# A change to a kernel

A Trainium2 kernel in Tile for eight cores. Each change is traced through the code before it is run; then its result is given, and at the end why.

## The inputs

From the reference program:

~~~python
kernel_name = 'mk_prb_d1_jaxref_r4_53ed4b'
~~~

The reference program's inputs, by name, type and shape, before any split over the cores:

~~~text
L0_attn_x: bfloat16 [4, 2048, 256]
L0_attn_w_in: bfloat16 [768, 256]
L0_attn_b_in: bfloat16 [768]
L0_attn_w_out: bfloat16 [256, 256]
L0_attn_b_out: bfloat16 [256]
L0_ffn_router_w: bfloat16 [32, 256]
L0_ffn_router_b: bfloat16 [32]
L0_ffn_weights1: bfloat16 [32, 256, 64]
L0_ffn_bias1: bfloat16 [32, 64]
L0_ffn_weights2: bfloat16 [32, 64, 256]
L0_ffn_bias2: bfloat16 [32, 256]
~~~

## The kernel

This version passes the check below. Lines that stand in the diff are not repeated here, as marked.

~~~python
import numpy as np
from concourse import mybir, bass
from concourse.libnrt import get_dma_mask_from_physical, PhysicalAddress, logical_to_physical_core_id
BF = mybir.dt.bfloat16
F16 = mybir.dt.float16
F32 = mybir.dt.float32
U16 = mybir.dt.uint16
I32 = mybir.dt.int32
ET = mybir.EngineType
OP = mybir.AluOpType
AF = mybir.ActivationFunctionType
AX = mybir.AxisListType
# ... lines 13 to 34 stand in the diff
def _bf16_bits(a):
    u = np.ascontiguousarray(a, dtype=np.float32).view(np.uint32)
    return ((u + 0x7FFF + ((u >> 16) & 1)) >> 16).astype(np.uint16)
def _f16_bits(a):
    return np.ascontiguousarray(a, dtype=np.float16).view(np.uint16)
def _consts():
    p = np.arange(128)[:, None]
    q = np.arange(128)[None, :]
    one = np.ones((128, 1))
    parts = [
# ... lines 45 to 56 stand in the diff
    for name, a, dt in parts:
        off[name] = (n, a.shape[1], dt)
        cols.append(a)
        n += a.shape[1]
    return np.concatenate(cols, axis=1), off
def kernel(tc, ins, outs):
    nc = tc.nc
    out = outs[0]
    x = ins["L0_attn_x"]
    xv = x[:, :, :].rearrange("a n c -> (a n) c").rearrange("(s p j) c -> s p j c", p=128, j=4)
    outv = out[:, :, :].rearrange("b (s p j) c -> (b s) p j c", p=128, j=4).rearrange("(q t) p j c -> q t p j c", t=2)
    carr, coff = _consts()
# ... lines 69 to 77 stand in the diff
        cstA = pool.tile([128, nA], U16, name="cstA")
        cstB = pool.tile([128, carr.shape[1] - nA], U16, name="cstB")
        ones = pool.tile([128, 128], BF, name="ones")
        def K(name):
            o, n, dt = coff[name]
            return (cstA[:, o:o + n] if o < nA else cstB[:, o - nA:o - nA + n]).bitcast(dt)
        def bank(dt=F32, tag="m"):
            return pp.tile([128, 512 if dt is F32 else 1024], dt, tag=tag, name=tag, bufs=1 if tag == "w" else 7)
        ident = K("ident")
        wr = pool.tile([32, 256], BF, name="wr")
        rb = pool.tile([128, 32], BF, name="rb")
        win = pool.tile([128, 6, 256], BF, name="win")
        wout = pool.tile([128, 2, 256], BF, name="wout")
        w1 = pool.tile([128, 32, 128], BF, name="w1")
        w2 = pool.tile([128, 16, 256], BF, name="w2")
        b1 = pool.tile([16, 128], BF, name="b1")
        selb = pool.tile([16, 16 * C], U16, name="selb")
        b2b = pool.tile([128, 4, 256], BF, name="b2b")
        bin_ = pool.tile([128, 768], BF, name="bin")
        bo = pool.tile([128, 256], BF, name="bo")
        gate = pool.tile([128, 128], BF, name="gate")
        epst = pool.tile([128, 1], F32, name="epst")
        dum = pool.tile([128, 1], F32, name="dum")
        xT = pool.tile([128, 2, 2, 512], BF, name="xT")
        xn = pool.tile([128, 2, 4, 256], BF, name="xn")
        S2 = range(2)
        xnT = [pool.tile([128, 512, 2], BF, name=f"xnT{s}") for s in S2]
        xs = [[pool.tile([128, NS // 2, 2], BF, name=f"xs{s}{h}") for h in S2] for s in S2]
        ys = [pool.tile([128, NS + 4, 2], BF, name=f"ys{s}") for s in S2]
        yt = [pool.tile([128, 516, 2], BF, name=f"yt{s}") for s in S2]
        h = [pool.tile([128, 16, C], BF, name=f"h{s}") for s in S2]
        idxd = [pool.tile([128, NS // 16], U16, name=f"idxd{s}") for s in S2]
        idxc = [pool.tile([128, 33], U16, name=f"idxc{s}") for s in S2]
        ohT = [pool.tile([128, 128], BF, name=f"ohT{s}") for s in S2]
        mv = [pool.tile([128, 4, 2], F32, name=f"mv{s}") for s in S2]
        lnv = [pool.tile([128, 4], F32, name=f"lnv{s}") for s in S2]
        rstd = [pool.tile([128, 4], F32, name=f"rstd{s}") for s in S2]
        std = [pool.tile([128, 4], F32, name=f"std{s}") for s in S2]
        st = [pool.tile([128, 4, 6], F32, name=f"st{s}") for s in S2]
        ta = [pool.tile([128, 4, 32], F32, name=f"ta{s}") for s in S2]
        tb = [pool.tile([128, 4, 32], F32, name=f"tb{s}") for s in S2]
        z = [pool.tile([128, 4, 32], F32, name=f"z{s}") for s in S2]
        oha = pool.tile([128, 2, 4, 32], BF, name="oha")
        oh = [oha[:, s] for s in S2]
        cnt = pool.tile([128, 8], F32, name="cnt")
        xz = [pool.tile([128, 4, 32], F32, name=f"xz{s}") for s in S2]
        oht = [pool.tile([128, 4, 32], F16, name=f"oht{s}") for s in S2]
        q48 = [pool.tile([128, 4, 48], F16, name=f"q48{s}") for s in S2]
        i16s = [pool.tile([16, NS // 16], F16, name=f"i16s{s}") for s in S2]
        cs = [pool.tile([128, 4, 8], F16, name=f"cs{s}") for s in S2]
# ... lines 128 to 138 stand in the diff
        wq = pool.tile([128, 2, 16, 32], BF, name="wq")
        wk = pool.tile([128, 2, 16, 32], BF, name="wk")
        wv = pool.tile([128, 2, 256], BF, name="wv")
        woT = pool.tile([128, 2, 256], BF, name="woT")
        bqp = pool.tile([128, 16, 32], BF, name="bqp")
        xa0 = pool.tile([128, 2, 256], F32, name="xa0")
# ... lines 145 to 152 stand in the diff
        obT = [pool.tile([128, 2, 128], BF, name=f"obT{s}") for s in S2]
        def loads():
# ... lines 155 to 177 stand in the diff
            nc.sync.dma_start(out=w2[:, 8:16], in_=w2d_[:, 8:16])
            for j in range(4):
                nc.sync.dma_start(out=b2b[32 * j:32 * j + 32, j, :], in_=ins["L0_ffn_bias2"][:, :])
            nc.sync.dma_start(out=wout[:], in_=ins["L0_attn_w_out"][:, :].rearrange("(i p) c -> p i c", p=128))
        def memsets():
# ... lines 183 to 192 stand in the diff
        b3 = lambda a: a.unsqueeze(2).broadcast_to(sh)
# ... lines 194 to 199 stand in the diff
                return f
            return put
        def tr4(key, src):
            B[key] = bank(BF)
            for j in range(4):
                nc.tensor.transpose(B[key][:, 128 * j:128 * j + 128], src(j), ident)
        @op("wrt")
        def _():
            B["wr"] = bank(BF)
            for k in S2:
                nc.tensor.transpose(B["wr"][:, 32 * k:32 * k + 32], wr[:, k::2], ident[0:32, 0:32])
        @op("wrc")
        def _():
            nc.scalar.copy(wrT[:], B["wr"][:, 0:64].rearrange("p (k e) -> p k e", k=2))
        @op("sum")
        def _():
            B["sum"] = bank()
            for k in S2:
                nc.tensor.matmul(B["sum"][:, 0:32], lhsT=ones[:], rhs=wrT[:, k, :], start=(k == 0), stop=(k == 1))
        @op("sumc")
        def _():
            nc.scalar.copy(sb_[:], B["sum"][:, 0:32])
        def bn(s, j):
            nc.vector.bn_stats(out=st[s][:, j, :], in_=xt[:, s, j, :])
        def ag(s):
# ... lines 225 to 236 stand in the diff
            for j in range(4):
# ... lines 238 to 262 stand in the diff
            nc.tensor.matmul(rp[s][:, 0:128], lhsT=K("tri"), rhs=oh[s].rearrange("p j e -> p (j e)"), start=True, stop=False)
            for j in range(3):
                nc.tensor.matmul(rp[s][:, 32 * (j + 1):128], lhsT=ones[:], rhs=oh[s][:, j:j + 1, :].broadcast_to([128, 3 - j, 32]), start=False, stop=(j == 2))
        def r_rm(s):
# ... lines 267 to 272 stand in the diff
        def idx_mm(s):
            p1[s] = bank()
            for r in range(3):
                for j in range(4):
                    nc.tensor.matmul(p1[s][0:16, 32 * r:32 * r + 32], lhsT=q48[s][:, j, 16 * r:16 * r + 16], rhs=oht[s][:, j, :], start=(j == 0), stop=(j == 3))
        def r_i16(s):
            nc.vector.tensor_scalar(out=i16s[s][:], in0=p1[s][0:16, 0:NS // 16], scalar1=511.0, scalar2=None, op0=OP.min)
        def rep_mm(s):
# ... lines 281 to 294 stand in the diff
            nc.tensor.matmul(ipc[s][:, 0:32], lhsT=K("m16"), rhs=cs[s][:].rearrange("p j a -> p (j a)"), start=True, stop=True)
        def r_idxc(s):
            nc.vector.tensor_scalar(out=idxc[s][:, 0:32], in0=ipc[s][:, 0:32], scalar1=float(NS - 1), scalar2=0.0, op0=OP.min, op1=OP.max)
        def oh_tr(s):
# ... lines 299 to 314 stand in the diff
        def f2(s, b, hf):
            yp = B["y", s, b, hf] = [bank(), bank()]
# ... lines 317 to 347 stand in the diff
        w2d = pool.tile([128, 256], BF, name="w2d")
        ohTd = pool.tile([128, 128], BF, name="ohTd")
        sel1 = pool.tile([16, 1], BF, name="sel1")
        sel2 = pool.tile([32, 2], BF, name="sel2")
# ... lines 352 to 358 stand in the diff
                for s in S2:
                    TT(out=ta[s][:], in0=z[s][:], in1=b3(mx[s][:]), op=OP.is_equal)
                    TT(out=ta[s][:], in0=ta[s][:], in1=b2_(K("desc")), op=OP.mult)
                    nc.vector.tensor_reduce(out=kd[s][:], in_=ta[s][:], axis=AX.X, op=OP.max)
                    TT(out=ohv[s][:], in0=b2_(K("desc")), in1=b3(kd[s][:]), op=OP.is_equal)
                    nc.tensor.transpose(pt[:, 0:128], ohv[s][:].rearrange("p j e -> p (j e)"), ident)
                    nc.vector.tensor_copy(ohTd[:], pt[:, 0:128])
                    nc.vector.memset(ohT[s][:], 0.0)
                    for j in range(4):
# ... lines 368 to 374 stand in the diff
                        nc.vector.tensor_copy(sel1[:], ident[0:16, bass.ds(q, 1)])
                        nc.vector.tensor_copy(sel2[:], ident[0:32, bass.ds(2 * q, 2)])
                        nc.tensor.matmul(hp[:], lhsT=b1[:], rhs=sel1[:].broadcast_to([16, 512]), start=True, stop=False)
                        for par in S2:
                            for k in S2:
                                nc.tensor.matmul(hp[64 * par:64 * par + 64, :], lhsT=w1d[:, par, 64 * k:64 * k + 64], rhs=xnT[s][:, :, k], start=False, stop=False)
                        for par in S2:
                            nc.tensor.matmul(hp[64 * par:64 * par + 64, :], lhsT=sel2[:, par:par + 1].broadcast_to([32, 64]), rhs=nohT[s][:], start=False, stop=True)
                        nc.scalar.activation(hd[:], hp[:], AF.Relu)
# ... lines 384 to 390 stand in the diff
            for _ in range(n):
                nc.tensor.matmul(wt[:], lhsT=ones[:], rhs=ones[:].unsqueeze(1).broadcast_to([128, 4, 128]), start=True, stop=True)
        @op("bqp")
        def _():
            nc.scalar.mul(bqp[0:1, :, 0:16], bin_[0:1, 0:256].rearrange("p (h d) -> p h d", d=16), 0.25)
        def pw(k):
            pb = B["pw", k] = bank(BF)
            for i in range(6):
                nc.tensor.transpose(pb[:, 128 * i:128 * i + 128], win[:, i, k::2], ident)
        def pwe(k, i):
            src = B["pw", k][:, 256 * i:256 * i + 256]
            if i == 2:
                nc.scalar.copy(wv[:, k, :], src)
            else:
                src = src.rearrange("p (h d) -> p h d", d=16)
                if i == 0:
                    nc.scalar.mul(wq[:, k, :, 0:16], src, 0.25)
                else:
                    nc.scalar.copy(wk[:, k, :, 0:16], src)
        @op("po")
        def _():
            pb = B["po"] = bank(BF)
            for k in S2:
                for i in S2:
# ... lines 415 to 478 stand in the diff
            TT(out=ob[s][:], in0=B["o", s][:, 0:272].rearrange("p (h d) -> p h d", d=17)[:, :, 0:16], in1=rs[s][:].unsqueeze(2).broadcast_to([128, 16, 16]), op=OP.mult)
        def ot_mm(s):
            pb = B["ot", s] = bank(BF)
# ... lines 482 to 553 stand in the diff
~~~

## The check

Each version is built for the chip and then run in the instruction-level simulator with its race detector on. The run must end, and the outputs must be finite and agree with the reference within bounds. A version can fail by a data race, a semaphore race, a deadlock, NaN or inf, wrong values, a read of memory that it has not written, or a refusal by the build. The simulator fills memory that was never written with NaN and refuses most reads of bytes that still belong to an earlier tile. Tile gives a tile its slot at its first write; tiles of one tag take their slots in the order in which the code first writes them, while other ready work may be reordered; a deadlock over slots is found when the kernel is built.

## Change 1, to the kernel above

~~~diff
--- before.py
+++ after.py
@@ -13,22 +13,25 @@
 C = 48
 E = 32
 NS = E * C
+NT = 1024
 NEG = -1.0e9
 BIG = 1.0e30
-YENG = ["aaaaadad", "dadadaaa"]
+ENG = dict(zip("adg", ("xev01 xev00 xev10 xev11 ohtc0 xnev00 xnev01 ohtc1 idxd0 ve0 xnev11 ye0011 ye0000 ye0111 ye0100 ye0101 qe1 ye1000 ye1001 ye1010 ye1011 ye1111 ye1110 ye1100 mte0 ve1 ote0 ote1", "xn02 z0 xn01 xn03 xn00 sl0 cs0 xn12 xn13 xn10 sl1 xnev10 cs1 qe0 idxd1 ye0010 ye0001 ye0110 ye1101 poe mte1", "ta0 tb0 ta1 tb1 z1 dd0 oht0 oht1 dd1 xn11")))
+ENG = {n: k for k, v in ENG.items() for n in v.split()}
+STORES = "o02 o01 o03 r02 r01 r03 o11 o12 o13 r11 r12 o00 r13 o10 r00 r10"
 ORDER = """
-w4 bn00 bn01 wrt xtr00 wrc bn02 xtr01 xev00 sum bn03 gate xev01 xtr11 ag0 xtr10 bn12 sumc std0 lg0
-bn10 xev11 tb0 xev10 ta0 pw0 rstd0 tu0 pw1 xn02 pwe01 lg1 w3 z0 pwe00 mx0 pwe10 xn01 bqp oh0 pwe11
-bn11 rank0 pwe02 xn00 ohtr0 w2 pwe12 rm0 ohtc0 xn03 rk0 oht0 xntr00 q480 xntr01 xnev00 bn13 idx0 w2
-dd0 xnev01 ag1 i160 ta1 std1 rep0 kd0 km0 expt tb1 idxd0 qm0 tu1 bs0 g00 rstd1 z1 xn10 vm0 w1 mx1
-qe0 oh1 xn13 g01 ve0 f100 oht1 xn12 xn11 rank1 sl0 dd1 ohtr1 rl00 xntr10 rm1 xntr11 ohtc1 rk1 xnev10
-f2000 q481 f2001 xnev11 ke0 idx1 ye0010 f101 i161 ye0011 flc ye0000 rep1 km1 idxd1 rl01 kd1 fls cs0
-g10 ye0001 flm bs1 f2010 sl1 ovf ye0100 ye0101 icm0 f2011 sm01 idxc0 cs1 ye0110 ye0111 g11 sm00 mx02
-c0 qm1 mx03 mx00 f110 qe1 mx01 icm1 f111 rl10 idxc1 ke1 mt0 f2100 rl11 fn02 ye1001 ye1000 fn03 fn01
-mte0 out02 f2111 out01 f2101 ye1110 out03 f2110 ye1010 ye1111 sm11 X0 ye1101 ye1100 ye1011 sm10 mx12
-c1 pm01 mx13 mx10 mx11 pm00 ex02 ex03 fn11 ex00 mt1 fn12 out11 fn13 mte1 out12 ex01 po pm11 out13
-poe X1 pm10 ex13 ex12 pv0 ex11 vm1 w2 ex10 orc0 onm0 ve1 ot0 pv1 ote0 pr0 w1 orc1 onm1 pra0 ot1 ote1
-fn00 pr1 w2 out00 pra1 X2 fn10 out10 X3
+w4 bn00 bn01 bn03 wrt xtr01 bn02 wrc xtr00 xev01 gate sum w1 ag0 sumc xtr10 bn12 std0 xtr11 w3 bn11
+xev00 bn10 bn13 xev10 ta0 lg0 rstd0 ag1 pw0 tb0 xev11 tu0 pw1 xn02 ta1 pwe01 z0 lg1 w4 std1 xn01 mx0
+pwe00 tu1 tb1 pwe11 oh0 pwe02 xn03 z1 rank0 xn00 pwe10 ohtr0 dd0 rm0 ohtc0 xntr00 mx1 pwe12 oht0 rk0
+xntr01 w1 oh1 xnev00 q480 rank1 oht1 kd0 xnev01 cn rstd1 idx0 dd1 sl0 cm bqp ca ohtr1 vm0 xn11 i160
+ohtc1 flm kd1 rep0 cs0 qm0 xn12 idxd0 rm1 ve0 xn13 g00 rk1 km0 xn10 q481 xntr11 idx1 xnev11 ovf ke0
+g01 xntr10 i161 sl1 f100 xnev10 cs1 qe0 rep1 f101 rl00 idxd1 g10 icm1 f2001 rl01 idxc1 f2000 ye0011
+ye0010 icm0 f2011 ye0000 idxc0 km1 g11 ye0001 ye0111 ye0110 sm0 ke1 f2010 mx03 qm1 ye0100 mx01
+ye0101 f110 qe1 mx02 c0 mx00 sm1 rl10 f2100 mx13 f111 ye1000 mx11 ye1001 f2101 mx10 rl11 fn02 fn01
+ye1010 out02 f2111 ye1011 out01 fn03 ye1111 X02 f2110 out03 X01 mt0 ye1110 ye1101 ye1100 X03 fn00
+vm1 mte0 out00 c1 po mx12 ve1 pm0 poe mt1 w2 ex00 ex03 mte1 ex02 fn11 pm1 out11 ex01 X11 pv00 pv01
+ex10 fn12 fn13 out12 ex13 pv02 pv10 pv03 out13 fn10 w1 ex11 X12 orc0 X13 onm0 ex12 pv11 pv13 out10
+ot0 pv12 w1 ote0 orc1 onm1 pr0 ot1 w2 pra0 ote1 X00 pr1 pra1 X10
 """
 def input_shard_spec():
     return {"L0_attn_x": (("core_a", "core_b"), "hbm", None)}
@@ -45,12 +48,15 @@
         ("ident", _bf16_bits(p == q), BF),
         ("tri", _bf16_bits(p < q), BF),
         ("desc", _f16_bits(one * (32 - np.arange(32))[None, :]), F16),
+        ("e48", _f16_bits(one * (48 * np.arange(32))[None, :]), F16),
         ("i48", _f16_bits(one * np.arange(48)[None, :]), F16),
         ("tok", _f16_bits(p + 128 * np.arange(4)[None, :]), F16),
         ("m16", _f16_bits(p % 16 == q % 16), F16),
         ("a8", _f16_bits(p // 16 == np.arange(8)[None, :]), F16),
-        ("mask", _bf16_bits(np.where(q <= p, 0.0, NEG)), BF),
-        ("maskT", _bf16_bits(np.where(p <= q, 0.0, NEG)), BF),
+        ("mask", _bf16_bits(np.where(q <= p % 32, 0.0, NEG)[:, 0:32]), BF),
+        ("maskT", _bf16_bits(np.where(p % 32 <= q, 0.0, NEG)[:, 0:32]), BF),
+        ("qcon", _bf16_bits(np.where(p == 0, 1.0, (p < 4) & (q // 32 < p))), BF),
+        ("kcon", _bf16_bits(np.where(p % 32 == 16, 1.0, np.where((p % 32 > 16) & (p % 32 < 20) & (p % 32 - 16 == q // 32), NEG, 0.0))), BF),
     ]
     off, cols = {}, []
     n = 0
@@ -69,9 +75,11 @@
     cdram = nc.inline_tensor(carr, name="consts47")
     selq = _bf16_bits(np.arange(16)[:, None] == (np.arange(16 * C)[None, :] // C))
     sdram = nc.inline_tensor(selq, name="selq47")
+    crow = np.arange(512)[None, :] % 32
+    qrows = nc.inline_tensor(_bf16_bits(crow == 17 + np.arange(3)[:, None]), name="qrows47")
     TT = nc.vector.tensor_tensor
     with tc.sbuf_pool(name="sb", bufs=1) as pool, tc.psum_pool(name="ps", bufs=1) as pp:
-        every = pool.tile([128, 7, 2, 1024], BF, name="every")
+        every = [[pool.tile([128, 7, 256], BF, name=f"every{s}{j}") for j in range(4)] for s in range(2)]
         xt = pool.tile([128, 2, 4, 256], BF, name="xt")
         res = pool.tile([128, 2, 4, 256], BF, name="res")
         nA = coff["mask"][0]
@@ -128,11 +136,7 @@
         mx = [pool.tile([128, 4], F32, name=f"mx{s}") for s in S2]
         kd = [pool.tile([128, 4], F32, name=f"kd{s}") for s in S2]
         rk = [pool.tile([128, 2, 4], F32, name=f"rk") ][0]
-        bs = [pool.tile([128, 4], F32, name=f"bs{s}") for s in S2]
-        sa = [pool.tile([128, 4], F32, name=f"sa{s}") for s in S2]
-        sb2 = [pool.tile([128, 4], F32, name=f"sb2{s}") for s in S2]
         si = [pool.tile([128, 4], F32, name=f"si{s}") for s in S2]
-        ov = pool.tile([128, 8], BF, name="ov")
         flag = pool.tile([128, 1], I32, name="flag")
         wrT = pool.tile([128, 2, 32], BF, name="wrT")
         sb_ = pool.tile([128, 32], F32, name="sbc")
@@ -145,8 +149,8 @@
         qT = [pool.tile([128, 4, 128], BF, name=f"qT{s}") for s in S2]
         kT = [pool.tile([128, 4, 128], BF, name=f"kT{s}") for s in S2]
         va = [pool.tile([128, 16, 17], BF, name=f"va{s}") for s in S2]
-        nm = [pool.tile([128, 128], BF, name=f"nm{s}") for s in S2]
-        mT = [pool.tile([128, 128], BF, name=f"mT{s}") for s in S2]
+        nm = [pool.tile([128, 4, 128], BF, name=f"nm{s}") for s in S2]
+        qm = [pool.tile([128, 4, 128], BF, name=f"qm{s}") for s in S2]
         pe = [pool.tile([128, 16, 128], BF, name=f"pe{s}") for s in S2]
         rs = [pool.tile([128, 16], F32, name=f"rs{s}") for s in S2]
         ob = [pool.tile([128, 16, 16], BF, name=f"ob{s}") for s in S2]
@@ -155,23 +159,26 @@
             w1v = w1[:].rearrange("p e (k h) -> p e k h", k=2)
             w1d_ = ins["L0_ffn_weights1"][:, :, :].rearrange("e (p k) h -> p e k h", k=2)
             w2d_ = ins["L0_ffn_weights2"][:, :, :].rearrange("(q r) h c -> (r h) q c", r=2)
-            nc.sync.dma_start(out=xt[:, 0], in_=xv[0])
+            nc.sync.dma_start(out=xt[:, 0, 0:2], in_=xv[0][:, 0:2])
+            nc.sync.dma_start(out=xt[:, 0, 2:4], in_=xv[0][:, 2:4])
+            nc.vector.memset(bqp[:].bitcast(F32), 0.0)
+            nc.vector.memset(bin_[:].bitcast(F32)[:, 256:384], 0.0)
             nc.scalar.dma_start(out=cstA[:], in_=cdram[:, 0:nA])
-            nc.sync.dma_start(out=wr[:], in_=ins["L0_ffn_router_w"][:, :])
+            nc.scalar.dma_start(out=wr[:], in_=ins["L0_ffn_router_w"][:, :])
             nc.scalar.dma_start(out=rb[:], in_=ins["L0_ffn_router_b"][:].partition_broadcast(128))
             nc.sync.dma_start(out=xt[:, 1], in_=xv[1])
+            nc.sync.dma_start(out=cstB[:], in_=cdram[:, nA:])
+            nc.sync.dma_start(out=bqp[1:4].bitcast(U16), in_=qrows[:, :].rearrange("r (h d) -> r h d", d=32))
+            nc.sync.dma_start(out=bin_[0:1, :], in_=ins["L0_attn_b_in"][:].unsqueeze(0))
             nc.gpsimd.memset(epst[:], 1e-5)
             nc.gpsimd.memset(ones[:], 1.0)
-            nc.scalar.activation(dum[:], epst[:], AF.Sqrt)
+            nc.scalar.preload_act_table_set("natural_log_exp_and_others")
             nc.scalar.dma_start(out=win[:], in_=ins["L0_attn_w_in"][:, :].rearrange("(i p) c -> p i c", p=128))
-            nc.scalar.dma_start(out=cstB[:], in_=cdram[:, nA:])
             nc.sync.dma_start(out=w1v[:, 0:16], in_=w1d_[:, 0:16])
-            nc.gpsimd.memset(bin_[:].bitcast(F32)[:, 256:384], 0.0)
-            nc.gpsimd.memset(bo[:].bitcast(F32), 0.0)
-            nc.gpsimd.dma_start(out=bin_[0:1, :], in_=ins["L0_attn_b_in"][:].unsqueeze(0))
-            nc.gpsimd.dma_start(out=bo[0:1, :], in_=ins["L0_attn_b_out"][:].unsqueeze(0))
             nc.gpsimd.dma_start(out=b1[:], in_=ins["L0_ffn_bias1"][:, :].rearrange("(q r) h -> q (r h)", r=2))
             nc.gpsimd.dma_start(out=selb[:], in_=sdram[:, :])
+            nc.gpsimd.memset(bo[:].bitcast(F32), 0.0)
+            nc.gpsimd.dma_start(out=bo[0:1, :], in_=ins["L0_attn_b_out"][:].unsqueeze(0))
             nc.gpsimd.memset(b2b[:].bitcast(F32), 0.0)
             nc.sync.dma_start(out=w2[:, 0:8], in_=w2d_[:, 0:8])
             nc.sync.dma_start(out=w1v[:, 16:32], in_=w1d_[:, 16:32])
@@ -183,10 +190,9 @@
             f = lambda ap: nc.gpsimd.memset(ap, 0.0)
             f(wq[:].bitcast(F32)[:, :, :, 8:16])
             f(wk[:].bitcast(F32)[:, :, :, 8:16])
-            f(bqp[:].bitcast(F32))
             for s in S2:
                 nc.gpsimd.memset(idxc[s][:, 32:33], 0)
-                f(nm[s][:].bitcast(F32)[:, 8:64])
+                f(nm[s][:].bitcast(F32))
                 f(ys[s][:].bitcast(F32)[:, NS:NS + 4, 0])
                 nc.gpsimd.memset(va[s][:, :, 16:17], 1.0)
         sh = [128, 4, 32]
@@ -194,6 +200,13 @@
         b2_ = lambda a: a.unsqueeze(1).broadcast_to(sh)
         ops = {}
         B = {}
+        def V(n):
+            return nc.gpsimd if ENG.get(n) == "g" else nc.vector
+        def copy(n, out, in_):
+            if ENG.get(n) == "d":
+                nc.vector.tensor_copy(out, in_)
+            else:
+                nc.scalar.copy(out, in_)
         def op(name):
             def put(f):
                 ops[name] = f
@@ -225,12 +238,10 @@
             for j in range(4):
                 nc.vector.bn_aggr(out=mv[s][:, j, :], in_=st[s][:, j, :])
         def stds(s):
-            nc.scalar.activation(std[s][:], mv[s][:, :, 1], AF.Sqrt, bias=epst[:])
+            nc.scalar.activation(lnv[s][:], mv[s][:, :, 1], AF.Ln, bias=epst[:])
+            nc.scalar.activation(std[s][:], lnv[s][:], AF.Exp, scale=0.5)
         def r_rstd(s):
             nc.vector.reciprocal(rstd[s][:], std[s][:])
-        @op("expt")
-        def _():
-            nc.scalar.activation(dum[:], epst[:], AF.Exp)
         lg = {}
         def logits(s):
             lg[s] = bank()
@@ -238,25 +249,19 @@
                 for k in S2:
                     nc.tensor.matmul(lg[s][:, 32 * j:32 * j + 32], lhsT=xT[:, k, s, 128 * j:128 * j + 128], rhs=wrT[:, k, :], start=(k == 0), stop=(k == 1))
         def r_ta(s):
-            TT(out=ta[s][:], in0=b2_(sb_[:]), in1=b3(mv[s][:, :, 0]), op=OP.mult)
+            V(f"ta{s}").tensor_tensor(out=ta[s][:], in0=b2_(sb_[:]), in1=b3(mv[s][:, :, 0]), op=OP.mult)
         def r_tb(s):
-            TT(out=tb[s][:], in0=b2_(rb[:]), in1=b3(std[s][:]), op=OP.mult)
+            V(f"tb{s}").tensor_tensor(out=tb[s][:], in0=b2_(rb[:]), in1=b3(std[s][:]), op=OP.mult)
         def r_tu(s):
-            TT(out=tb[s][:], in0=tb[s][:], in1=ta[s][:], op=OP.subtract)
+            TT(out=ta[s][:], in0=lg[s][:, 0:128].rearrange("p (j e) -> p j e", j=4), in1=ta[s][:], op=OP.subtract)
         def r_z(s):
-            TT(out=z[s][:], in0=lg[s][:, 0:128].rearrange("p (j e) -> p j e", j=4), in1=tb[s][:], op=OP.add)
+            V(f"z{s}").tensor_tensor(out=z[s][:], in0=ta[s][:], in1=tb[s][:], op=OP.add)
         def r_mx(s):
             nc.vector.tensor_reduce(out=mx[s][:], in_=z[s][:], axis=AX.X, op=OP.max)
         def r_oh(s):
             TT(out=oh[s], in0=z[s][:], in1=b3(mx[s][:]), op=OP.is_equal)
-        def r_dd(s):
-            TT(out=ta[s][:], in0=oh[s], in1=b2_(K("desc")), op=OP.mult)
-        def r_kd(s):
-            nc.vector.tensor_reduce(out=kd[s][:], in_=ta[s][:], axis=AX.X, op=OP.max)
         def r_oht(s):
-            TT(out=oht[s][:], in0=oh[s], in1=b3(K("tok")), op=OP.mult)
-        def r_bs(s):
-            nc.vector.tensor_scalar(out=bs[s][:], in0=kd[s][:], scalar1=float(-C), scalar2=float(NS), op0=OP.mult, op1=OP.add)
+            V(f"oht{s}").tensor_tensor(out=oht[s][:], in0=oh[s], in1=b3(K("tok")), op=OP.mult)
         rp = {}
         def rank_mm(s):
             rp[s] = bank()
@@ -267,6 +272,12 @@
             TT(out=xz[s][:], in0=oh[s], in1=rp[s][:, 0:128].rearrange("p (j e) -> p j e", j=4), op=OP.mult)
         def r_rk(s):
             nc.vector.tensor_reduce(out=rk[:, s, :], in_=xz[s][:], axis=AX.X, op=OP.add)
+        def r_dd(s):
+            V(f"dd{s}").tensor_tensor(out=ta[s][:], in0=oh[s], in1=b2_(K("e48")), op=OP.mult)
+        def r_kd(s):
+            nc.vector.tensor_reduce(out=kd[s][:], in_=ta[s][:], axis=AX.X, op=OP.add)
+        def r_slot(s):
+            V(f"sl{s}").tensor_tensor(out=si[s][:], in0=rk[:, s, :], in1=kd[s][:], op=OP.add)
         def r_q48(s):
             TT(out=q48[s][:], in0=K("i48").unsqueeze(1).broadcast_to([128, 4, 48]), in1=rk[:, s, :].unsqueeze(2).broadcast_to([128, 4, 48]), op=OP.is_equal)
         ip, p1 = {}, {}
@@ -281,14 +292,12 @@
             ip[s] = bank()
             nc.tensor.matmul(ip[s][:, 0:NS // 16], lhsT=K("m16")[0:16, :], rhs=i16s[s][:], start=True, stop=True)
         def r_idx(s):
-            nc.vector.tensor_copy(idxd[s][:].rearrange("p (e r) -> p r e", r=3), ip[s][:, 0:NS // 16].rearrange("p (r e) -> p r e", r=3))
+            copy(f"idxd{s}", idxd[s][:].rearrange("p (e r) -> p r e", r=3), ip[s][:, 0:NS // 16].rearrange("p (r e) -> p r e", r=3))
         def gather(s, hf):
             h2 = NS // 2
             nc.gpsimd.indirect_copy(xs[s][hf][:].bitcast(F32)[:, :, 0], xnT[s][:].bitcast(F32)[:, :, 0], idxd[s][:, h2 // 16 * hf:h2 // 16 * (hf + 1)], i_know_this_is_slow=True)
-        def r_slot(s):
-            TT(out=si[s][:], in0=rk[:, s, :], in1=bs[s][:], op=OP.add)
         def r_cs(s):
-            TT(out=cs[s][:], in0=K("a8").unsqueeze(1).broadcast_to([128, 4, 8]), in1=si[s][:].unsqueeze(2).broadcast_to([128, 4, 8]), op=OP.mult)
+            V(f"cs{s}").tensor_tensor(out=cs[s][:], in0=K("a8").unsqueeze(1).broadcast_to([128, 4, 8]), in1=si[s][:].unsqueeze(2).broadcast_to([128, 4, 8]), op=OP.mult)
         ipc = {}
         def idxc_mm(s):
             ipc[s] = bank()
@@ -299,16 +308,16 @@
             B["oh", s] = bank(BF)
             nc.tensor.transpose(B["oh", s][:, 0:128], oh[s].rearrange("p j e -> p (j e)"), ident)
         def oh_tc(s):
-            nc.scalar.copy(ohT[s][:], B["oh", s][:, 0:128])
-        def r_xn(s, j, e=None):
-            (e or nc.vector).tensor_scalar(out=xn[:, s, j, :], in0=xt[:, s, j, :], scalar1=mv[s][:, j, 0:1], scalar2=rstd[s][:, j:j + 1], op0=OP.subtract, op1=OP.mult)
+            copy(f"ohtc{s}", ohT[s][:], B["oh", s][:, 0:128])
+        def r_xn(s, j):
+            V(f"xn{s}{j}").tensor_scalar(out=xn[:, s, j, :], in0=xt[:, s, j, :], scalar1=mv[s][:, j, 0:1], scalar2=rstd[s][:, j:j + 1], op0=OP.subtract, op1=OP.mult)
         def f1(s, b):
             hp = B["h", s, b] = bank()
             nc.tensor.matmul(hp[:, 0:8 * C], lhsT=b1[:], rhs=selb[:, 8 * C * b:8 * C * b + 8 * C].bitcast(BF), start=True, stop=False)
             for o in range(8):
-                for par in S2:
-                    e = 16 * b + 2 * o + par
-                    for k in S2:
+                for k in S2:
+                    for par in S2:
+                        e = 16 * b + 2 * o + par
                         nc.tensor.matmul(hp[64 * par:64 * par + 64, o * C:o * C + C], lhsT=w1[:, e, 64 * k:64 * k + 64], rhs=xs[s][b][:, (2 * o + par) * C:(2 * o + par) * C + C, k], start=False, stop=(o == 7 and k == 1))
         def relu(s, b):
             nc.scalar.activation(h[s][:, 8 * b:8 * b + 8, :], B["h", s, b][:, 0:8 * C].rearrange("p (a c) -> p a c", c=C), AF.Relu)
@@ -317,31 +326,33 @@
             for o in range(8):
                 for par in S2:
                     nc.tensor.matmul(yp[par][:, o * C:o * C + C], lhsT=w2[64 * par:64 * par + 64, 8 * b + o, 128 * hf:128 * hf + 128], rhs=h[s][64 * par:64 * par + 64, 8 * b + o, :], start=True, stop=True)
-        def yev(s, b, hf, par, eng):
+        def yev(s, b, hf, par):
             dst = ys[s][:, 0:NS, :].rearrange("p (q r c) f -> p q r c f", r=2, c=C)[:, 8 * b:8 * b + 8, par, :, hf]
             src = B["y", s, b, hf][par][:, 0:8 * C].rearrange("p (a c) -> p a c", c=C)
-            if eng == "a":
-                nc.scalar.copy(dst, src)
-            else:
-                nc.vector.tensor_copy(dst, src)
+            copy(f"ye{s}{b}{hf}{par}", dst, src)
         def combine(s):
             nc.gpsimd.indirect_copy(yt[s][:].bitcast(F32)[:, :, 0], ys[s][:].bitcast(F32)[:, :, 0], idxc[s][:], i_know_this_is_slow=True)
         def fin(s, j):
             f = B["f", s, j] = bank()
-            nc.tensor.matmul(f[:, 0:256], lhsT=ohT[s][:], rhs=b2b[:, j, :], start=True, stop=False)
+            nc.tensor.matmul(f[:, 0:256], lhsT=ohT[s][:], rhs=b2b[:, j, :], start=(j % 2 == 0), stop=False)
             for hf in S2:
                 nc.tensor.matmul(f[:, 128 * hf:128 * hf + 128], lhsT=yt[s][:, 128 * j:128 * j + 128, hf], rhs=gate[:], start=False, stop=(hf == 1))
         def out_(s, j):
-            nc.vector.scalar_tensor_tensor(out=res[:, s, j, :], in0=B["f", s, j][:, 0:256], scalar=0.0, in1=xa0[:, s, :] if j == 0 else xt[:, s, j, :], op0=OP.max, op1=OP.add)
-        def flag_calc():
-            nc.vector.tensor_reduce(out=cnt[:], in_=oha[:].rearrange("p s j e -> p (s j) e"), axis=AX.X, op=OP.add)
-            nc.vector.tensor_scalar(out=cnt[:], in0=cnt[:], scalar1=1.5, scalar2=None, op0=OP.is_ge)
-            nc.vector.scalar_tensor_tensor(out=ov[:], in0=rk[:].rearrange("p s j -> p (s j)"), scalar=float(C), in1=cnt[:], op0=OP.is_ge, op1=OP.max)
-        def flag_sum():
+            nc.vector.scalar_tensor_tensor(out=xa0[:, s, :] if j == 0 else res[:, s, j, :], in0=B["f", s, j][:, 0:256], scalar=0.0, in1=xt[:, s, j, :], op0=OP.max, op1=OP.add)
+        @op("cn")
+        def _():
             B["fl"] = bank()
-            nc.tensor.matmul(B["fl"][:, 0:8], lhsT=ones[:], rhs=ov[:], start=True, stop=True)
-        def flag_max():
-            nc.vector.tensor_reduce(out=flag[:], in_=B["fl"][:, 0:8], axis=AX.X, op=OP.max)
+            for j in range(4):
+                nc.tensor.matmul(B["fl"][:, 0:64], lhsT=ones[:], rhs=oha[:, :, j, :], start=(j == 0), stop=(j == 3))
+        @op("cm")
+        def _():
+            nc.vector.tensor_reduce(out=cnt[:, 0:1], in_=B["fl"][:, 0:64], axis=AX.X, op=OP.max)
+        @op("ca")
+        def _():
+            nc.vector.tensor_reduce(out=cnt[:, 1:2], in_=B["fl"][:, 0:64], axis=AX.X, op=OP.add)
+        @op("flm")
+        def _():
+            nc.vector.scalar_tensor_tensor(out=flag[:], in0=cnt[:, 0:1], scalar=8.5, in1=cnt[:, 1:2], op0=OP.is_ge, op1=OP.add)
         ohv = [pool.tile([128, 4, 32], BF, name=f"ohv{s}") for s in S2]
         nohT = [pool.tile([32, 512], BF, name=f"nohT{s}") for s in S2]
         w1d = pool.tile([128, 2, 128], BF, name="w1d")
@@ -352,7 +363,7 @@
         hd = pool.tile([128, 512], BF, name="hd")
         def overflow():
             val = nc.values_load(flag[0:1, 0:1], skip_runtime_bounds_check_because="it is only compared with zero")
-            with tc.If(val > 0, preferred_fallthrough_block=False):
+            with tc.If(val > NT, preferred_fallthrough_block=True):
                 nc.vector.memset(gate[:], 0.0)
                 pt, hp = bank(BF), bank()
                 yf = [bank(), bank()]
@@ -368,7 +379,7 @@
                         nc.tensor.transpose(pt[0:32, 128 * j:128 * j + 128], ohv[s][:, j, :], ident)
                     nc.vector.tensor_scalar(out=nohT[s][:], in0=pt[0:32, 0:512], scalar1=1.0, scalar2=BIG, op0=OP.subtract, op1=OP.mult)
                     for j in range(4):
-                        nc.tensor.matmul(yf[j // 2][:, 256 * (j % 2):256 * (j % 2) + 256], lhsT=ohTd[:], rhs=b2b[:, j, :], start=True, stop=False)
+                        nc.tensor.matmul(yf[j // 2][:, 256 * (j % 2):256 * (j % 2) + 256], lhsT=ohTd[:], rhs=b2b[:, j, :], start=(j % 2 == 0), stop=False)
                     with tc.For_i(0, 16, 1) as q:
                         nc.vector.tensor_copy(w1d[:], w1[:, bass.ds(2 * q, 2), :])
                         nc.vector.tensor_copy(w2d[:], w2[:, bass.ds(q, 1), :].rearrange("p a c -> p (a c)"))
@@ -384,7 +395,8 @@
                         for j in range(4):
                             nc.tensor.matmul(yf[j // 2][:, 256 * (j % 2):256 * (j % 2) + 256], lhsT=hd[:, 128 * j:128 * j + 128], rhs=w2d[:], start=False, stop=False)
                     for j in range(4):
-                        nc.tensor.matmul(yf[j // 2][:, 256 * (j % 2):256 * (j % 2) + 256], lhsT=gate[:], rhs=w2d[:], start=False, stop=True)
+                        nc.tensor.matmul(yf[j // 2][:, 256 * (j % 2):256 * (j % 2) + 256], lhsT=gate[:], rhs=w2d[:], start=False, stop=(j % 2 == 1))
+                    for j in range(4):
                         nc.vector.scalar_tensor_tensor(out=xt[:, s, j, :], in0=yf[j // 2][:, 256 * (j % 2):256 * (j % 2) + 256], scalar=0.0, in1=xt[:, s, j, :], op0=OP.max, op1=OP.add)
         wt = pp.tile([128, 512], F32, tag="w", name="w", bufs=1)
         def warm(n):
@@ -415,64 +427,63 @@
                     nc.tensor.transpose(pb[:, 256 * k + 128 * i:256 * k + 128 * i + 128], wout[:, i, 128 * k:128 * k + 128], ident)
         @op("poe")
         def _():
-            nc.scalar.copy(woT[:], B["po"][:, 0:512].rearrange("p (k o) -> p k o", k=2))
+            copy("poe", woT[:], B["po"][:, 0:512].rearrange("p (k o) -> p k o", k=2))
         grp = lambda w, k, t: w[:, k, 4 * t:4 * t + 4, :].rearrange("p a b -> p (a b)")
         def q_mm(s):
             pq = B["q", s] = bank()
             for t in range(4):
                 o = slice(128 * t, 128 * t + 128)
-                nc.tensor.matmul(pq[:, o], lhsT=bqp[:, 4 * t:4 * t + 4, :].rearrange("p a b -> p (a b)"), rhs=ones[:], start=True, stop=False)
+                nc.tensor.matmul(pq[:, o], lhsT=bqp[:, 4 * t:4 * t + 4, :].rearrange("p a b -> p (a b)"), rhs=K("qcon"), start=True, stop=False)
                 for k in S2:
                     nc.tensor.matmul(pq[:, o], lhsT=grp(wq, k, t), rhs=xnT[s][:, 0:128, k], start=False, stop=(k == 1))
         def q_ev(s):
-            nc.scalar.copy(qT[s][:], B["q", s][:].rearrange("p (t q) -> p t q", t=4))
+            copy(f"qe{s}", qT[s][:], B["q", s][:].rearrange("p (t q) -> p t q", t=4))
         def k_mm(s):
             pk = B["k", s] = bank()
             for t in range(4):
                 for k in S2:
                     nc.tensor.matmul(pk[:, 128 * t:128 * t + 128], lhsT=grp(wk, k, t), rhs=xnT[s][:, 0:128, k], start=(k == 0), stop=(k == 1))
         def k_ev(s):
-            nc.vector.tensor_copy(kT[s][:], B["k", s][:].rearrange("p (t q) -> p t q", t=4))
+            TT(out=kT[s][:], in0=B["k", s][:].rearrange("p (t q) -> p t q", t=4), in1=K("kcon").unsqueeze(1).broadcast_to([128, 4, 128]), op=OP.add)
         def v_mm(s):
             pv = B["v", s] = bank()
             nc.tensor.matmul(pv[:, 0:256], lhsT=ones[:], rhs=bin_[:, 512:768], start=True, stop=False)
             for k in S2:
                 nc.tensor.matmul(pv[:, 0:256], lhsT=xnT[s][:, 0:128, k], rhs=wv[:, k, :], start=False, stop=(k == 1))
         def v_ev(s):
-            nc.scalar.copy(va[s][:, :, 0:16], B["v", s][:, 0:256].rearrange("p (h d) -> p h d", d=16))
-        def smax_mm(s, gg):
-            gs = [2 * gg, 2 * gg + 1]
+            copy(f"ve{s}", va[s][:, :, 0:16], B["v", s][:, 0:256].rearrange("p (h d) -> p h d", d=16))
+        def qk(key, s, l, r, m):
+            gs = range(4)
             for g in gs:
-                sc = B["s", s, g] = bank()
-                nc.tensor.matmul(sc[:], lhsT=ident, rhs=K("mask").unsqueeze(1).broadcast_to([128, 4, 128]), start=True, stop=False)
+                B[key, s, g] = bank()
             for t in range(4):
                 for g in gs:
-                    nc.tensor.matmul(B["s", s, g][:, 128 * t:128 * t + 128], lhsT=qT[s][32 * g:32 * g + 32, t, :], rhs=kT[s][32 * g:32 * g + 32, t, :], start=False, stop=(t == 3))
+                    nc.tensor.matmul(B[key, s, g][:, 128 * t:128 * t + 128], lhsT=l[s][32 * g:32 * g + 32, t, :], rhs=r[s][32 * g:32 * g + 32, t, :], start=(t == 0), stop=False)
+            for g in gs:
+                for b in range(4):
+                    q = slice(32 * b, 32 * b + 32)
+                    nc.tensor.matmul(B[key, s, g][q, :].rearrange("p (t q) -> p t q", t=4)[:, :, q], lhsT=ident[q, q], rhs=K(m)[q, :].unsqueeze(1).broadcast_to([32, 4, 32]), start=False, stop=True, tile_position=(32 * b, 32 * b))
+        def smax_mm(s):
+            qk("s", s, qT, kT, "mask")
         def smax(s, g):
-            nc.vector.tensor_reduce(out=nm[s][:, 4 * g:4 * g + 4], in_=B["s", s, g][:].rearrange("p (t q) -> p t q", t=4), axis=AX.X, op=OP.max, negate=True)
+            nc.vector.tensor_reduce(out=nm[s][:, :, 32 * g + 16], in_=B["s", s, g][:].rearrange("p (t q) -> p t q", t=4), axis=AX.X, op=OP.max, negate=True)
         def mt_mm(s):
-            B["mt", s] = bank(BF)
-            nc.tensor.transpose(B["mt", s][:, 0:128], nm[s][:], ident)
+            B["mt", s] = bank()
+            nc.tensor.matmul(B["mt", s][:], lhsT=ident, rhs=qT[s][:].rearrange("p t q -> p (t q)"), start=True, stop=False)
+            for t in range(4):
+                nc.tensor.matmul(B["mt", s][:, 128 * t:128 * t + 128], lhsT=nm[s][:, t, :], rhs=ident, start=False, stop=(t == 3))
         def mt_ev(s):
-            nc.scalar.copy(mT[s][:], B["mt", s][:, 0:128])
-        def p_mm(s, gg):
-            gs = [2 * gg, 2 * gg + 1]
-            for g in gs:
-                sc = B["p", s, g] = bank()
-                nc.tensor.matmul(sc[:], lhsT=ident, rhs=K("maskT").unsqueeze(1).broadcast_to([128, 4, 128]), start=True, stop=False)
-                for t in range(4):
-                    nc.tensor.matmul(sc[:, 128 * t:128 * t + 128], lhsT=ident[:, 4 * g + t:4 * g + t + 1].broadcast_to([128, 128]), rhs=mT[s][:], start=False, stop=False)
-            for t in range(4):
-                for g in gs:
-                    nc.tensor.matmul(B["p", s, g][:, 128 * t:128 * t + 128], lhsT=kT[s][32 * g:32 * g + 32, t, :], rhs=qT[s][32 * g:32 * g + 32, t, :], start=False, stop=(t == 3))
+            copy(f"mte{s}", qm[s][:], B["mt", s][:].rearrange("p (t q) -> p t q", t=4))
+        def p_mm(s):
+            qk("p", s, kT, qm, "maskT")
         def p_exp(s, g):
             nc.scalar.activation(pe[s][:, 4 * g:4 * g + 4, :], B["p", s, g][:].rearrange("p (t q) -> p t q", t=4), AF.Exp)
-        def pv_mm(s):
-            o = B["o", s] = bank()
-            for g in range(4):
-                for t in range(4):
-                    hd_ = 4 * t + g
-                    nc.tensor.matmul(o[:, 17 * hd_:17 * hd_ + 17], lhsT=pe[s][:, 4 * g + t, :], rhs=va[s][:, hd_, :], start=True, stop=True)
+        def pv_mm(s, g):
+            if ("o", s) not in B:
+                B["o", s] = bank()
+            for t in range(4):
+                hd_ = 4 * t + g
+                nc.tensor.matmul(B["o", s][:, 17 * hd_:17 * hd_ + 17], lhsT=pe[s][:, 4 * g + t, :], rhs=va[s][:, hd_, :], start=True, stop=True)
         def o_rec(s):
             nc.vector.reciprocal(rs[s][:], B["o", s][:, 0:272].rearrange("p (h d) -> p h d", d=17)[:, :, 16])
         def o_nrm(s):
@@ -482,72 +493,81 @@
             for k in S2:
                 nc.tensor.transpose(pb[:, 128 * k:128 * k + 128], ob[s][:, 8 * k:8 * k + 8, :].rearrange("p h d -> p (h d)"), ident)
         def ot_ev(s):
-            nc.scalar.copy(obT[s][:], B["ot", s][:, 0:256].rearrange("p (k q) -> p k q", k=2))
+            copy(f"ote{s}", obT[s][:], B["ot", s][:, 0:256].rearrange("p (k q) -> p k q", k=2))
         def pr_mm(s):
             po = B["pr", s] = bank()
             nc.tensor.matmul(po[:, 0:256], lhsT=ones[:], rhs=bo[:], start=True, stop=False)
             for k in S2:
                 nc.tensor.matmul(po[:, 0:256], lhsT=obT[s][:, k, :], rhs=woT[:, k, :], start=False, stop=(k == 1))
         def pr_add(s):
-            TT(out=xa0[:, s, :], in0=B["pr", s][:, 0:256], in1=xt[:, s, 0, :], op=OP.add)
-        chunks = [(0, 1, 4), (1, 1, 4), (0, 0, 1), (1, 0, 1)]
+            TT(out=res[:, s, 0, :], in0=B["pr", s][:, 0:256], in1=xa0[:, s, :], op=OP.add)
+        first = []
         def phys(arm, rank):
             r0 = arm.logical - arm.logical % 8
             return PhysicalAddress.from_phys(logical_to_physical_core_id(r0 + rank, arm.node_id_4), node_id=arm.node_id_4)
-        def exchange(cc, i):
-            s, j0, j1 = chunks[i]
-            sl_ = slice(256 * j0, 256 * j1)
-            for arm in tc.SwitchCoreId([ET.Pool, ET.SP], n=128):
+        def send(cc, s, j):
+            i = 4 * s + j
+            first.append(i)
+            for arm in tc.SwitchCoreId([ET.Pool], n=128):
                 r = arm.logical % 8
                 if r != 0:
                     tgt = phys(arm, 0)
                     mask = get_dma_mask_from_physical(arm.pa.phys, tgt.phys)
-                    cc.remote_dma(every[:, r - 1, s, sl_], res[:, s, j0:j1, :].rearrange("p j c -> p (j c)"), remote_sem=cc.sems[i], pid=tgt.pnc, routing_id=tgt.rid, dma_engine_mask=mask)
-                else:
-                    if i == 0:
-                        cc.wait_entry_barrier(synchronizes=[every[:]])
-                    tot = sum(bin(get_dma_mask_from_physical(phys(arm, q).phys, arm.pa.phys)).count("1") for q in range(1, 8))
-                    nc.sync.dma_start(out=outv[0, s, :, j0:j1, :], in_=res[:, s, j0:j1, :])
-                    cc.wait_inc(cc.sems[i], tot, acquire=[every[:, :, s, sl_]])
-                    nc.sync.dma_start(out=outv[1:8, s, :, j0:j1, :].rearrange("q p j c -> p q j c"), in_=every[:, :, s, sl_].rearrange("p q (j c) -> p q j c", c=256))
+                    cc.remote_dma(every[s][j][:, r - 1, :], res[:, s, j, :], remote_sem=cc.sems[i], pid=tgt.pnc, routing_id=tgt.rid, dma_engine_mask=mask, local_sem=cc.sems[8])
+                    if len(first) == 8:
+                        cc.wait_inc(cc.sems[8], 8 * bin(mask).count("1"), acquire_for_writing=[res[:]], block_collective=True)
+                elif len(first) == 1:
+                    cc.wait_entry_barrier(synchronizes=[t[:] for e in every for t in e])
+        def stores(cc):
+            for arm in tc.SwitchCoreId([ET.Pool, ET.SP], n=128):
+                if arm.logical % 8 != 0:
+                    continue
+                tot = sum(bin(get_dma_mask_from_physical(phys(arm, q).phys, arm.pa.phys)).count("1") for q in range(1, 8))
+                for n in STORES.split():
+                    s, j = int(n[1]), int(n[2])
+                    if n[0] == "o":
+                        nc.sync.dma_start(out=outv[0, s, :, j, :], in_=res[:, s, j, :])
+                    else:
+                        cc.wait_inc(cc.sems[4 * s + j], tot, acquire=[every[s][j][:]])
+                        nc.sync.dma_start(out=outv[1:8, s, :, j, :].rearrange("q p c -> p q c"), in_=every[s][j][:])
         P = lambda f, *a: (lambda: f(*a))
         for s in S2:
             for k in S2:
                 ops[f"xtr{s}{k}"] = P(tr4, ("x", s, k), lambda j, s=s, k=k: xt[:, s, j, k::2])
-                ops[f"xev{s}{k}"] = lambda s=s, k=k: nc.scalar.copy(xT[:, k, s, :], B["x", s, k][:, 0:512])
+                ops[f"xev{s}{k}"] = lambda s=s, k=k: copy(f"xev{s}{k}", xT[:, k, s, :], B["x", s, k][:, 0:512])
                 ops[f"xntr{s}{k}"] = P(tr4, ("xn", s, k), lambda j, s=s, k=k: xn[:, s, j, k::2])
-                ops[f"xnev{s}{k}"] = lambda s=s, k=k: nc.scalar.copy(xnT[s][:, :, k], B["xn", s, k][:, 0:512])
+                ops[f"xnev{s}{k}"] = lambda s=s, k=k: copy(f"xnev{s}{k}", xnT[s][:, :, k], B["xn", s, k][:, 0:512])
                 ops[f"g{s}{k}"] = P(gather, s, k)
                 ops[f"f1{s}{k}"] = P(f1, s, k)
                 ops[f"rl{s}{k}"] = P(relu, s, k)
                 for hf in S2:
                     ops[f"f2{s}{k}{hf}"] = P(f2, s, k, hf)
                     for par in S2:
-                        ops[f"ye{s}{k}{hf}{par}"] = P(yev, s, k, hf, par, "d" if YENG[s][4 * k + 2 * hf + par] == "d" else "a")
+                        ops[f"ye{s}{k}{hf}{par}"] = P(yev, s, k, hf, par)
             for j in range(4):
                 ops[f"bn{s}{j}"] = P(bn, s, j)
                 ops[f"xn{s}{j}"] = P(r_xn, s, j)
                 ops[f"fn{s}{j}"] = P(fin, s, j)
                 ops[f"out{s}{j}"] = P(out_, s, j)
-                if j < 2:
-                    ops[f"sm{s}{j}"] = P(smax_mm, s, j)
-                    ops[f"pm{s}{j}"] = P(p_mm, s, j)
                 ops[f"mx{s}{j}"] = P(smax, s, j)
                 ops[f"ex{s}{j}"] = P(p_exp, s, j)
-            for n, f in dict(ag=ag, std=stds, rstd=r_rstd, lg=logits, ta=r_ta, tb=r_tb, tu=r_tu, z=r_z, mx=r_mx, oh=r_oh, dd=r_dd, kd=r_kd, oht=r_oht, bs=r_bs, rank=rank_mm, rm=r_rm, rk=r_rk, q48=r_q48, idx=idx_mm, i16=r_i16, rep=rep_mm, idxd=r_idx, sl=r_slot, cs=r_cs, icm=idxc_mm, idxc=r_idxc, ohtr=oh_tr, ohtc=oh_tc, c=combine, qm=q_mm, qe=q_ev, km=k_mm, ke=k_ev, vm=v_mm, ve=v_ev, mt=mt_mm, mte=mt_ev, pv=pv_mm, orc=o_rec, onm=o_nrm, ot=ot_mm, ote=ot_ev, pr=pr_mm, pra=pr_add).items():
+                ops[f"pv{s}{j}"] = P(pv_mm, s, j)
+            for n, f in dict(ag=ag, std=stds, rstd=r_rstd, lg=logits, ta=r_ta, tb=r_tb, tu=r_tu, z=r_z, mx=r_mx, oh=r_oh, dd=r_dd, kd=r_kd, sl=r_slot, oht=r_oht, rank=rank_mm, rm=r_rm, rk=r_rk, q48=r_q48, idx=idx_mm, i16=r_i16, rep=rep_mm, idxd=r_idx, cs=r_cs, icm=idxc_mm, idxc=r_idxc, ohtr=oh_tr, ohtc=oh_tc, c=combine, qm=q_mm, qe=q_ev, km=k_mm, sm=smax_mm, pm=p_mm, ke=k_ev, vm=v_mm, ve=v_ev, mt=mt_mm, mte=mt_ev, orc=o_rec, onm=o_nrm, ot=ot_mm, ote=ot_ev, pr=pr_mm, pra=pr_add).items():
                 ops[f"{n}{s}"] = P(f, s)
             ops[f"pw{s}"] = P(pw, s)
             for i in range(3):
                 ops[f"pwe{s}{i}"] = P(pwe, s, i)
         ops["gate"] = lambda: nc.vector.tensor_copy(gate[:], ident)
-        ops["flc"], ops["fls"], ops["flm"], ops["ovf"] = flag_calc, flag_sum, flag_max, overflow
+        ops["ovf"] = overflow
         for n in range(1, 9):
             ops[f"w{n}"] = P(warm, n)
         loads()
         memsets()
-        with tc.collective(replica_groups=[list(range(8))], shared_outs=[every[:]], sems=4) as cc:
-            for i in range(4):
-                ops[f"X{i}"] = P(exchange, cc, i)
+        with tc.collective(replica_groups=[list(range(8))], shared_outs=[t[:] for e in every for t in e], sems=9) as cc:
+            for s in S2:
+                for j in range(4):
+                    ops[f"X{s}{j}"] = P(send, cc, s, j)
             with tc.manual_schedule(engines={ET.PE, ET.Activation, ET.DVE, ET.Pool}):
                 for name in ORDER.split():
                     ops[name]()
+            stores(cc)
~~~

### Trace

1. The hunks in order.
   - Header: new `ENG`, `NT = 1024`, `STORES`, and a new `ORDER` that moves `ovf`, `xnev10` and others.
   - Constants: `e48`, `qcon`, `kcon`, 32-column masks, DRAM `qrows`.
   - Pool: `every` becomes eight [128,7,256] tiles; `bs`, `sa`, `sb2`, `ov`, `mT` go; `nm` widens, `qm` is new.
   - Loads and memsets: queues moved, table preload, full `nm` memset.
   - Router: Sqrt becomes Ln then Exp; `ta`, `tb`, `z`, `dd`, `oht`, some `xn` go to Pool.
   - FFN: f1 loop order, `fin` start flag, `out_` target, new `cn`/`cm`/`ca`/`flm`.
   - Overflow: `tc.If(val > NT)`, start/stop flags on `yf`.
   - Attention: `qk`, mask by 32-row tiles, `mt` as matmul, `pv` per group.
   - Exchange: `send` with nine semaphores, `stores` after the schedule.

2. Constants and sizes. `e48` reaches 48·31 = 1488 and a slot reaches 1535, both exact in fp16. `every` stays 8·7·256·2 = 28672 bytes per partition, the old 7·2·1024·2. `nm` and `qm` add roughly 2.5 KiB, offset by smaller masks; growth is small.

3. Does any Pool operation touch PSUM? The `g` list is ta, tb, z1, dd, oht and xn11. `ta` reads `sb_` and `mv`; `tb` reads `rb` and `std`; `z1` reads `ta` and `tb`; `dd` and `oht` read `oh` and constants; `xn11` reads `xt`. `lg` is read only in `r_tu`, which stays on Vector. All Pool operands are SBUF, so this is legal.

4. Could seven "m" slots deadlock under the new order? Counting live banks along `ORDER`: after `xnev11`, live are q0 (`qm0`), k0 (`km0`), and p1 of s=1 (`idx1`), three. `overflow` adds pt, hp, yf0 and yf1, making seven. Later, `sm0` with k1 gives 5; `f2010` gives 6; `sm1` with h10 gives 5; `f2100` gives 6; `pm1` gives 6 (p01, f11 and four). The count never passes seven, so each allocation finds a slot freed by operations printed earlier.

5. The flag. `cn` sums `oha[:, :, j, :]` over partitions with `ones` and over four j, giving 64 counts, one per (s, e). `cm` takes the largest, `ca` the total. `flm` computes `(cnt[:,0:1] >= 8.5) + cnt[:,1:2]`. Without ties the total is 2·512 = 1024. Can the largest stay below 8.5? Each s shares 512 tokens among 32 experts, a mean of 16, so some count is at least 16. The comparison yields 1, the flag is at least 1025, and `val > NT` holds on every input. Capacity is C = 48, so 8.5 is not the overflow limit. The dense branch is always entered. By itself that is slow, not wrong, provided the branch has its inputs.

6. Inputs of the dense branch. For s = 0 and s = 1 it reads `z`, `mx`, `desc`, `b2b`, `w1`, `w2`, `b1`, `xt` and `rhs=xnT[s][:, :, k]` for k = 0 and 1. The order reads `xntr11 idx1 xnev11 ovf ke0 / g01 xntr10 i161 sl1 f100 xnev10`.
   - s=0: `xnev00` and `xnev01` both stand before `ovf`; `z0`, `mx0`, `ohtc0` too.
   - s=1: `xnev11` stands before and writes `xnT[1][:, :, 1]`. `xnev10`, the writer of `xnT[1][:, :, 0]`, stands after `ovf`, and even its source `xntr10` comes later.
   
   Does anything else fill these bytes? `memsets` covers wq, wk, idxc, nm, ys and va; `loads` names no `xnT`. Before the change `xnev10` and `xnev11` both preceded `ovf`, so the order was sound there.

7. Can scheduling rescue it? The engines are under `manual_schedule`, and dependencies come from program order: the read in `ovf` precedes the write in `xnev10`, so the write must wait for the read. An `If` block is also a unit that outside instructions do not enter. In the s = 1 pass, first trip q = 0, par = 0, k = 0, the matmul streams 512 columns of `xnT[1]` that nobody has written. Those bytes are the simulator's NaN fill. This occurs on every schedule, since step 5 shows the branch is always taken.

8. `fin`. It takes `f = B["f", s, j] = bank()`, a new bank for each j, yet starts with `start=(j % 2 == 0)`. In `overflow` two j share `yf[j // 2]`, so the same expression is right there. In `fin` j = 1 and j = 3 never clear the bits. The Trainium skill's PSUM page says that a matmul without `first_mm` adds where the bit is set. By `fn01` every slot has been written by matmuls; if the last holder was a score tile, the bits on columns 0 to 255 are still set, so `f` would then carry an earlier tile's sums. That is a second certain fault, reached after `ovf`.

9. Attention. In `qk` four banks each start at t = 0 and clear all quadrants; t = 1 to 3 find clear bits and overwrite. Mask tiles (32b, 32b) then add to quadrant b of each bank. They use other row tiles than the product in that bank, and the skill warns that different row tiles must not access one bank at once. The three other g products stand between; whether an overlap remains possible is a doubt, not traced here. `mt` starts over all 512 columns, then adds; sound.

10. Exchange. `local_sem=cc.sems[8]` is awaited as eight sends times the mask's bit count; each chunk has its own `cc.sems[4*s+j]`, so increments do not mix. `X02` is first on core 0 and calls the entry barrier. Every `res` chunk has its `out` or `pra` before its X.

11. Ranking. The always-taken dense branch reads unwritten `xnT[1][:, :, 0]` first; stale accumulation in `fn01` may follow; the row-tile overlap is only a doubt. The forecast is a refusal or report of a never-written read, with NaN in the values as the other way it could surface.

Verdict before the run: it reads memory that it has not written, or goes out of bounds (chance of passing: 4 in 100).

### Result

The version read memory that it had not written, or went out of bounds.

~~~text
concourse.bass_interp.WorkerFailure: Worker process crashed during simulation: 1 (exit code 1), 2 (exit code 1), 3 (exit code 1), 4 (exit code 1), 5 (exit code 1), 6 (exit code 1), 7 (exit code 1), 8 (exit code 1)
Worker 1 raised RuntimeError: Attempt to read data for sbuf tensor xnT1_130 (id: 35) accessed memory that's uninitialized
(The other workers' errors are in this exception's `raised`, and on stderr.)
~~~

## Trying a fix

Steps 5 to 7: `xnT1_130` is `xnT[1]`, read inside `ovf` before `xnev10`. The repair must restore the overflow limit and move `ovf` behind `xnev10`, since a true overflow also needs its input. Step 8's start flag in `fin` is mended too.

~~~diff
--- before.py
+++ after.py
@@ -25,6 +25,6 @@
 pwe00 tu1 tb1 pwe11 oh0 pwe02 xn03 z1 rank0 xn00 pwe10 ohtr0 dd0 rm0 ohtc0 xntr00 mx1 pwe12 oht0 rk0
 xntr01 w1 oh1 xnev00 q480 rank1 oht1 kd0 xnev01 cn rstd1 idx0 dd1 sl0 cm bqp ca ohtr1 vm0 xn11 i160
-ohtc1 flm kd1 rep0 cs0 qm0 xn12 idxd0 rm1 ve0 xn13 g00 rk1 km0 xn10 q481 xntr11 idx1 xnev11 ovf ke0
-g01 xntr10 i161 sl1 f100 xnev10 cs1 qe0 rep1 f101 rl00 idxd1 g10 icm1 f2001 rl01 idxc1 f2000 ye0011
+ohtc1 flm kd1 rep0 cs0 qm0 xn12 idxd0 rm1 ve0 xn13 g00 rk1 km0 xn10 q481 xntr11 idx1 xnev11 ke0
+g01 xntr10 i161 sl1 f100 xnev10 ovf cs1 qe0 rep1 f101 rl00 idxd1 g10 icm1 f2001 rl01 idxc1 f2000 ye0011
 ye0010 icm0 f2011 ye0000 idxc0 km1 g11 ye0001 ye0111 ye0110 sm0 ke1 f2010 mx03 qm1 ye0100 mx01
 ye0101 f110 qe1 mx02 c0 mx00 sm1 rl10 f2100 mx13 f111 ye1000 mx11 ye1001 f2101 mx10 rl11 fn02 fn01
@@ -335,5 +335,5 @@
         def fin(s, j):
             f = B["f", s, j] = bank()
-            nc.tensor.matmul(f[:, 0:256], lhsT=ohT[s][:], rhs=b2b[:, j, :], start=(j % 2 == 0), stop=False)
+            nc.tensor.matmul(f[:, 0:256], lhsT=ohT[s][:], rhs=b2b[:, j, :], start=True, stop=False)
             for hf in S2:
                 nc.tensor.matmul(f[:, 128 * hf:128 * hf + 128], lhsT=yt[s][:, 128 * j:128 * j + 128, hf], rhs=gate[:], start=False, stop=(hf == 1))
@@ -353,5 +353,5 @@
         @op("flm")
         def _():
-            nc.vector.scalar_tensor_tensor(out=flag[:], in0=cnt[:, 0:1], scalar=8.5, in1=cnt[:, 1:2], op0=OP.is_ge, op1=OP.add)
+            nc.vector.scalar_tensor_tensor(out=flag[:], in0=cnt[:, 0:1], scalar=C + 0.5, in1=cnt[:, 1:2], op0=OP.is_ge, op1=OP.add)
         ohv = [pool.tile([128, 4, 32], BF, name=f"ohv{s}") for s in S2]
         nohT = [pool.tile([32, 512], BF, name=f"nohT{s}") for s in S2]
~~~

Both halves of `xnT[1]` now precede `ovf`, and 48.5 marks only more than 48 tokens per expert. At the new place the q and h banks are live, so the branch's four make six of seven. `start=True` gives every `fin` bank a clean group. What remains is a fault hidden behind the first one, such as the mask's row tiles or the exchange; the printed code shows no certain one. Chance of passing: 82 in 100.

The patched version passed the check.

The run confirms a clean build and matching outputs on the drawn inputs; it does not show whether the branch was entered, and the patched version was not run on a chip. The patch cures both the limit and the order. It gives up the early place of `ovf`, which now waits behind `ke0`, `g01` and `f100`. No hunk was tested alone. On inputs without an overflow or a tie the restored limit would be enough to end the message, with the early read still in the branch; moving `ovf` is what removes that read. The `fin` hunk is likewise not proven. Step 9's doubt about the row tiles is not mended.

## Why change 1 failed

The rule is that an input of a branch must be written before it is read there in program order whenever the branch is entered, and here the guard lets it be entered on every input; it follows from the code and the message. Before the change `xnev10` stood ahead of `ovf`, and the limit was a rank of at least C.

A chip's output would be wrong: for s = 1 the branch would take the k = 0 half of its input from leftover SBUF bytes and add the result to `xt`.

The trace in hindsight. The forecast before the first run was right. Steps 5 to 7 decided it and hold.

Step 1 is loose in saying that `z` goes to Pool: only `z1` does, as step 3 lists, and `z0` stays on Vector.

Step 2 is false in "add roughly 2.5 KiB, offset by smaller masks". Over both s, `nm` grows by 1536 bytes per partition and `qm` adds 2048, together 3584; with the 512 of `mT` taken off the growth is 3072. The masks save 384, but `e48`, `qcon` and `kcon` add 576.

Step 8 calls its fault "certain" without tracing which tile last held the slot, so that part rests on a guess. The first run stopped earlier, and the patched version mends the flag together with the rest, so neither run shows it.

Step 4 agrees with both builds. In the patched version `ovf` meets two live banks instead of three, the q and h ones, and its four make six. Step 9 is false in saying that the mask tiles use other row tiles than the product in their bank: the product of bank g uses rows 32g to 32g + 31, so the mask tile with b = g uses the same ones, and only the other three differ. Its three products of other g stand between product and mask only for bank 0; for bank 3 the twelve mask matmuls of the other banks do. The row-tile doubt falls away for the tiles with b different from g as well: the skill's measured collision is between row tiles of one tiling mode, and the product (32 rows by 128 columns) and the mask tile (32 by 32) are not of one mode; those lines also stand in the patched version.

To carry over. When a change alters both the threshold of a rarely taken branch and the order around it, bound the flag by arithmetic on the inputs, then check that everything the branch reads is written before it in the new order. A pass in which the branch may have stayed untaken does not prove its reads.
